# A change to a kernel

A Trainium2 kernel in Tile. Each change is traced through the code before it is run; then its result is given, and at the end why.

## The inputs

From the reference program:

~~~python
kernel_name = 'mk_gnn_ffn_d1_gnn_r8_61fc6c'
~~~

The reference program's inputs, by name, type and shape:

~~~text
x: float32 [384, 1024]
src: int32 [12288]
dst: int32 [12288]
edge_type_5: int32 [12288]
L0_gnn_edge_type_weights: float32 [4]
L0_gnn_wq: float32 [1024, 1024]
L0_gnn_bq: float32 [1024]
L0_gnn_wk: float32 [1024, 1024]
L0_gnn_bk: float32 [1024]
L0_gnn_wv: float32 [1024, 1024]
L0_gnn_bv: float32 [1024]
L0_gnn_wiq: float32 [1024, 1024]
L0_gnn_biq: float32 [1024]
L0_gnn_wik: float32 [1024, 1024]
L0_gnn_bik: float32 [1024]
L0_gnn_wiv: float32 [1024, 1024]
L0_gnn_biv: float32 [1024]
L0_gnn_wo: float32 [1024, 1024]
L0_gnn_bo: float32 [1024]
L0_ffn_w1_w: float32 [512, 1024]
L0_ffn_w1_s: float32 [512]
L0_ffn_w2_w: float32 [512, 1024]
L0_ffn_w2_s: float32 [512]
L0_ffn_h1_w: float32 [512, 512]
L0_ffn_h1_s: float32 [512]
L0_ffn_h2_w: float32 [512, 512]
L0_ffn_h2_s: float32 [512]
L0_ffn_w3_w: float32 [1024, 512]
L0_ffn_w3_s: float32 [1024]
~~~

## The kernel

This version passes the check below.

~~~python
from contextlib import ExitStack
import concourse.bass as bass
import concourse.tile as tile
from concourse import mybir
from concourse.masks import make_identity
from concourse._compat import with_exitstack
FP = mybir.dt.float32
FR = mybir.dt.float32r
BF = mybir.dt.bfloat16
HF = mybir.dt.float16
I32 = mybir.dt.int32
U16 = mybir.dt.uint16
AF = mybir.ActivationFunctionType
ALU = mybir.AluOpType
N = 384
F = 1024
FH = 512
E = 12288
H = 16
D = 64
P = 128
NT = N // P
KF = F // P
KH = FH // P
NCOL = E // P
HN = N // 2
HK = KF // 2
DEEP = 2
AHEAD = 3
CHUNK = 8
CELLS = N * N
EPS = 1e-5
FAR = 1e30
BQ, BK, BV, BIQ, BIK, W1S, W2S, H1S, H2S = 0, 8, 16, 24, 32, 40, 44, 48, 52
NVEC = 56
@with_exitstack
def gnn_ffn_kernel(ctx: ExitStack, tc: tile.TileContext, x, edges, etw, vecs, rows,
                   wq, wiq, wk, wik, wv, wiv, wo, w1, w2, h1, h2, w3, out):
    nc = tc.nc
    const = ctx.enter_context(tc.tile_pool(name="const", bufs=1))
    wpool = ctx.enter_context(tc.tile_pool(name="weights", bufs=4))
    act = ctx.enter_context(tc.tile_pool(name="act", bufs=1))
    stage = ctx.enter_context(tc.tile_pool(name="stage", bufs=2))
    small = ctx.enter_context(tc.tile_pool(name="small", bufs=4))
    ps_mm = ctx.enter_context(tc.tile_pool(name="ps_mm", bufs=2, space=bass.MemoryType.PSUM))
    engines = mybir.EngineType
    order = ctx.enter_context(ExitStack())
    order.enter_context(tc.manual_schedule(
        engines={engines.SP, engines.Activation, engines.DVE, engines.PE}))
    xs = act.tile([P, NT, F], FP, name="xs")
    for queue, c in ((nc.sync, slice(0, FH)), (nc.scalar, slice(FH, F))):
        queue.dma_start(xs[:, 0, c], x[:P, c])
    for t in (1, 2):
        nc.sync.dma_start(xs[:, t, :], x[t * P:(t + 1) * P, :])
    ed = const.tile([P, 3, NCOL], I32, name="ed")
    nc.scalar.dma_start(ed, edges)
    wt = const.tile([P, 4], FP, name="wt")
    vec = const.tile([P, NVEC], FP, name="vec")
    row = const.tile([P, 2, F], FP, name="row")
    def load_small():
        nc.sync.dma_start(vec, vecs)
        nc.sync.dma_start(wt, bass.AP(tensor=etw.tensor, offset=etw.offset, ap=[[0, P], [1, 4]]))
    def load_rows(at, first, n):
        nc.sync.dma_start(row[:, at:at + n, :], bass.AP(
            tensor=rows.tensor, offset=rows.offset + first * F, ap=[[0, P], [F, n], [1, F]]))
    def load_w(name, parts, rounded=False, between=None):
        w = wpool.tile([P, 8 * FH], FR if rounded else FP, tag="w", name=name)
        views, at = [], 0
        for src, c0, c1 in parts:
            k, n = src.shape[0] // P, c1 - c0
            v = w[:, at:at + k * n].rearrange("p (k n) -> p k n", k=k)
            queue = nc.gpsimd if rounded else nc.sync
            cuts = (0, n // 2, n) if between else (0, n)
            for a, b in zip(cuts, cuts[1:]):
                tc.keep_in_program_order(queue.dma_start(
                    v[:, :, a:b], src[:, c0 + a:c0 + b].rearrange("(k p) n -> p k n", p=P)))
                if a == 0 and between:
                    between()
            views.append(v)
            at += k * n
        return views
    ident = const.tile([P, P], FP, name="ident")
    make_identity(nc, ident)
    eps = const.tile([P, 1], FP, name="eps")
    nc.vector.memset(eps, EPS)
    ones = const.tile([P, 1], FP, name="ones")
    nc.vector.memset(ones, 1.0)
    negw = const.tile([P, 4], FP, name="negw")
    biks = const.tile([P, KF], FP, name="biks")
    nmask = const.tile([P, NT, N], FP, name="nmask")
    def statistics(t, st, i):
        nc.vector.bn_stats(st[:, i, :], xs[:, t, i * FH:(i + 1) * FH])
    def moments(t, st=None):
        if st is None:
            st = small.tile([P, 2, 6], FP, name="st")
            for i in range(2):
                statistics(t, st, i)
        mv = small.tile([P, 2], FP, name="mv")
        nc.vector.bn_aggr(mv, st.rearrange("p a b -> p (a b)"))
        sd = small.tile([P, 1], FP, name="sd")
        nc.scalar.activation(sd, mv[:, 1:2], AF.Sqrt, bias=eps, scale=1.0)
        rs = small.tile([P, 1], FP, name="rs")
        nc.vector.reciprocal(rs, sd)
        mr = small.tile([P, 1], FP, name="mr")
        nc.vector.scalar_tensor_tensor(mr, mv[:, 0:1], -1.0, rs, op0=ALU.mult, op1=ALU.mult)
        return mv, rs, mr
    def layernorm(t, xn, st=None):
        mv, rs, mr = moments(t, st)
        nc.vector.tensor_scalar(xn[:, :FH], xs[:, t, :FH], mv[:, 0:1], rs,
                                op0=ALU.subtract, op1=ALU.mult)
        nc.scalar.activation(xn[:, FH:], xs[:, t, FH:], AF.Identity, bias=mr, scale=rs)
    def matmul_T(w, src, o):
        nk = w.shape[1]
        ps = ps_mm.tile([P, 512], FP, tag="mm", name="ps")
        for k in range(nk):
            nc.tensor.matmul(ps[:, :N], lhsT=w[:, k, o * P:(o + 1) * P], rhs=src[:, k, :],
                             start=(k == 0), stop=(k == nk - 1))
        return ps[:, :N]
    def matmul_R(w, src, t):
        nk = w.shape[1]
        ps = ps_mm.tile([P, 512], FP, tag="mm", name="ps")
        for k in range(nk):
            nc.tensor.matmul(ps[:, :w.shape[2]], lhsT=src[:, k, t * P:(t + 1) * P], rhs=w[:, k, :],
                             start=(k == 0), stop=(k == nk - 1))
        return ps[:, :w.shape[2]]
    halves = lambda name, w: [(f"{name}{i}", [(w, i * FH, (i + 1) * FH)]) for i in range(2)]
    plan = (halves("wq", wq) + halves("wiq", wiq) + halves("wv", wv) + halves("wiv", wiv)
            + halves("wk", wk) + halves("wik", wik) + halves("wo", wo))
    ffn = [("w1", [(w1, 0, FH)]), ("w2", [(w2, 0, FH)]),
           ("h12", [(h1, 0, FH), (h2, 0, FH)]), ("w3", [(w3, 0, F)])]
    early = []
    queue = []
    def prefetch(between=None):
        if plan:
            queue.append(load_w(*plan.pop(0), between=between))
    prefetch(load_small)
    pieces = [(w, i) for w in (w1, w2, h1, h2, w3)
              for i in range(w.shape[0] * w.shape[1] // (P * F))]
    lows = const.tile([P, len(pieces)], FP, name="lows")
    def inspect(raws):
        for raw in raws:
            at = lows.shape[1] - len(pieces)
            w, i = pieces.pop(0)
            nc.sync.dma_start(raw, bass.AP(tensor=w.tensor, offset=w.offset + i * P * F,
                                           ap=[[F, P], [1, F]]))
            low = raw.bitcast(U16).rearrange("p (f two) -> p f two", two=2)[:, :, 0]
            nc.scalar.activation(low, low, AF.Copy, accum_out=lows[:, at:at + 1])
    q2T = act.tile([P, KF, N], FP, name="q2T")
    xT = act.tile([P, KF, N], FP, tag="xT", name="xT")
    with tc.tile_pool(name="edge", bufs=1) as ep, tc.tile_pool(name="krow", bufs=2) as krp, \
            tc.tile_pool(name="table", bufs=1, space=bass.MemoryType.DRAM) as dram:
        tab = dram.tile([CELLS + DEEP * P, 1], FP, name="tab")
        keyd = dram.tile([NCOL, P], FP, name="keyd")
        nc.gpsimd.memset(nmask, 0.0)
        for t in range(NT):
            nc.gpsimd.affine_select(nmask[:, t, :], nmask[:, t, :], pattern=[[1, N]], base=-t * P,
                                    channel_multiplier=-1, compare_op=ALU.not_equal, fill=1.0)
        jp = ep.tile([P, DEEP * P], I32, name="jp")
        nc.gpsimd.iota(jp, pattern=[[1, DEEP * P]], base=0, channel_multiplier=-1)
        spare = ep.tile([P, CHUNK], FP, name="spare")
        nc.gpsimd.iota(spare, pattern=[[0, CHUNK // DEEP], [P, DEEP]], base=CELLS,
                       channel_multiplier=1, allow_small_or_imprecise_dtypes=True)
        later = jp.bitcast(FP)
        bare = ep.tile([P, NT, N], FP, name="bare")
        edf = ep.tile([P, 2, NCOL], FP, name="edf")
        key = ep.tile([P, NCOL], FP, name="key")
        keyr = ep.tile([NCOL, P], FP, name="keyr")
        sp = ep.tile([P, 4, 4], FP, name="sp")
        sts = [small.tile([P, 2, 6], FP, name="st") for _ in range(NT)]
        mvs, sds, rss, mrs, xn = {}, {}, {}, {}, {}
        wide, narrow = slice(0, FH), slice(FH, F)
        def warm(n):
            pt = ps_up.tile([P, 4, P], FP, tag="up", name="pw")
            for i in range(n):
                nc.tensor.transpose(pt[:, i % 4, :], ident, ident)
        def deviation(t):
            mvs[t] = small.tile([P, 2], FP, name="mv")
            nc.vector.bn_aggr(mvs[t], sts[t].rearrange("p a b -> p (a b)"))
            sds[t] = small.tile([P, 1], FP, name="sd")
            nc.scalar.activation(sds[t], mvs[t][:, 1:2], AF.Sqrt, bias=eps, scale=1.0)
        def scales(t):
            rss[t] = small.tile([P, 1], FP, name="rs")
            nc.vector.reciprocal(rss[t], sds[t])
            mrs[t] = small.tile([P, 1], FP, name="mr")
            nc.vector.scalar_tensor_tensor(mrs[t], mvs[t][:, 0:1], -1.0, rss[t],
                                           op0=ALU.mult, op1=ALU.mult)
            xn[t] = stage.tile([P, F], FP, tag="stage", name="xn")
        def normal(t):
            nc.vector.tensor_scalar(xn[t][:, wide], xs[:, t, wide], mvs[t][:, 0:1], rss[t],
                                    op0=ALU.subtract, op1=ALU.mult)
            nc.scalar.activation(xn[t][:, narrow], xs[:, t, narrow], AF.Identity, bias=mrs[t],
                                 scale=rss[t])
        pts = {}
        def turned(t):
            for g in range(2):
                pts[t, g] = ps_up.tile([P, 4, P], FP, tag="up", name="pt")
                for i in range(4):
                    k = 4 * g + i
                    nc.tensor.transpose(pts[t, g][:, i, :], xn[t][:, k * P:(k + 1) * P], ident)
        def evicted(t, g, copy):
            copy(xT[:, 4 * g:4 * g + 4, t * P:(t + 1) * P], pts.pop((t, g)))
        with tc.tile_pool(name="ps_up", bufs=5, space=bass.MemoryType.PSUM) as ps_up:
            warm(24)
            statistics(0, sts[0], 0)
            statistics(0, sts[0], 1)
            deviation(0)
            statistics(1, sts[1], 0)
            scales(0)
            normal(0)
            turned(0)
            warm(10)
            statistics(1, sts[1], 1)
            deviation(1)
            evicted(0, 0, nc.scalar.copy)
            statistics(2, sts[2], 0)
            scales(1)
            normal(1)
            evicted(0, 1, nc.scalar.copy)
            turned(1)
            statistics(2, sts[2], 1)
            deviation(2)
            nc.vector.tensor_copy(edf, ed[:, 0:2, :])
            scales(2)
            normal(2)
            evicted(1, 0, nc.scalar.copy)
            nc.vector.scalar_tensor_tensor(key, edf[:, 0, :], float(N), edf[:, 1, :],
                                           op0=ALU.mult, op1=ALU.add)
            turned(2)
            kt = ps_mm.tile([P, 512], FP, tag="mm", name="kt")
            nc.tensor.transpose(kt[:NCOL, :P], key, ident)
            evicted(1, 1, nc.scalar.copy)
            evicted(2, 0, nc.vector.tensor_copy)
            evicted(2, 1, nc.scalar.copy)
            nc.vector.tensor_copy(keyr, kt[:NCOL, :P])
            nc.sync.dma_start(keyd, keyr)
        nc.vector.scalar_tensor_tensor(sp[:, 0, :], wt, -1.0, wt, op0=ALU.mult, op1=ALU.max)
        nc.scalar.activation(sp[:, 1, :], sp[:, 0, :], AF.Exp, scale=-1.0)
        nc.scalar.activation(sp[:, 2, :], sp[:, 1, :], AF.Ln, bias=1.0, scale=1.0)
        nc.vector.tensor_scalar(later, jp, 0.0, None, op0=ALU.is_gt)
        nc.vector.tensor_scalar(bare, nmask, 0.0, FAR, op0=ALU.is_equal, op1=ALU.mult)
        nc.vector.scalar_tensor_tensor(sp[:, 3, :], wt, 0.0, sp[:, 2, :], op0=ALU.max, op1=ALU.add)
        nc.vector.tensor_scalar(negw, sp[:, 3, :], -1.0, None, op0=ALU.mult)
        nc.vector.scalar_tensor_tensor(bare, nmask, negw[:, 3:4], bare, op0=ALU.mult, op1=ALU.add)
        cells = tab[:CELLS, 0].rearrange("(t p m) -> p t m", t=NT, p=P)
        cnt = ep.tile([P, NCOL], FP, name="cnt")
        cell = ep.tile([P, NCOL], I32, name="cell")
        val = ep.tile([P, NCOL], FP, name="val")
        def values():
            ty = ep.tile([P, NCOL], I32, name="ty")
            nc.vector.tensor_scalar(ty, ed[:, 2, :], 3.0, None, op0=ALU.add)
            ty3 = ep.tile([P, NCOL], I32, name="ty3")
            nc.vector.tensor_single_scalar(ty3, ty, 3, op=ALU.bitwise_and)
            for j in range(4):
                vj = ep.tile([P, NCOL], FP, tag="vj", name="vj")
                nc.vector.tensor_scalar(vj if j else val, ty3, float(j), negw[:, j:j + 1],
                                        op0=ALU.is_equal, op1=ALU.mult)
                if j:
                    nc.vector.tensor_add(val, val, vj)
        def keys(c0):
            n = min(CHUNK + DEEP - 1, NCOL - c0)
            kr = krp.tile([P, CHUNK + DEEP - 1, P], FP, tag="kr", name="kr")
            src = keyd[c0:c0 + n, :]
            nc.sync.dma_start(kr[:, :n, :], bass.AP(tensor=src.tensor, offset=src.offset,
                                                    ap=[[0, P], [P, n], [1, P]]))
            return kr.rearrange("p c j -> p (c j)")
        def targets(c0, krf):
            for j in range(CHUNK):
                c = c0 + j
                w = min(DEEP, NCOL - c) * P
                jk = krp.tile([P, DEEP * P], BF, tag="jk", name="jk")
                nc.vector.scalar_tensor_tensor(jk[:, :w], krf[:, j * P:j * P + w], key[:, c:c + 1],
                                               later[:, :w], op0=ALU.is_equal, op1=ALU.mult,
                                               accum_out=cnt[:, c:c + 1])
            s = slice(c0, c0 + CHUNK)
            lost = krp.tile([P, CHUNK], FP, tag="lost", name="lost")
            nc.vector.scalar_tensor_tensor(lost, cnt[:, s], 0.0, spare, op0=ALU.is_gt, op1=ALU.mult)
            nc.vector.tensor_tensor(cell[:, s], key[:, s], lost, op=ALU.max)
        sent = []
        def after(ins, earlier):
            tc.add_manual_dep(ins, earlier.name, mybir.DependencyInfo(
                mybir.DependencyClass.Sync, mybir.DependencyReason.DATA), reason="table")
        def scatter(c0):
            for c in range(c0, c0 + CHUNK):
                i = nc.gpsimd.indirect_dma_start(
                    out=tab, in_=val[:, c:c + 1], in_offset=None,
                    out_offset=bass.IndirectOffsetOnAxis(ap=cell[:, c:c + 1], axis=0)).ins
                for other in sent[-DEEP + 1:]:
                    tc.declare_no_dep(i, other, reason="no cell in common")
                if len(sent) >= DEEP:
                    after(i, sent[-DEEP])
                sent.append(i)
        nc.vector.tensor_scalar(biks, vec[:, BIK:BIK + KF], -0.125, None, op0=ALU.mult)
        krs = [keys(0)]
        nc.sync.dma_start(cells, bare)
        def chunk():
            c0 = len(sent)
            if c0 + CHUNK < NCOL:
                krs.append(keys(c0 + CHUNK))
            targets(c0, krs.pop(0))
            if c0 == 0:
                values()
            scatter(c0)
        def project(src, name, bias):
            dst = act.tile([P, KF, N], FP, tag="t", name=name, bufs=2)
            for half in range(2):
                (w,) = queue.pop(0)
                for i in range(4):
                    o = 4 * half + i
                    ps = matmul_T(w, src, i)
                    nc.scalar.activation(dst[:, o, :], ps, AF.Identity, bias=bias[:, o:o + 1])
                prefetch()
            return dst
        def minus(to, a, b):
            nc.vector.tensor_tensor(to, a, b, op=ALU.subtract)
        def row_sums(src, tag):
            sums = act.tile([P, 4, HK, HN], FP, tag=tag, name="sums")
            s1, s2, s3, s4 = (sums[:, i] for i in range(4))
            (a11, a12), (a21, a22) = ([src[:, k:k + HK, r:r + HN] for k in (0, HK)]
                                      for r in (0, HN))
            minus(s3, a11, a21)
            nc.vector.tensor_add(s1, a21, a22)
            minus(s2, s1, a11)
            minus(s4, a12, s2)
            return s1, s2, s3, s4
        def blocks(at=0):
            left, right = queue[at][0], queue[at + 1][0]
            return left[:, :HK, :], right[:, :HK, :], left[:, HK:, :], right[:, HK:, :]
        def third(at=0):
            b11, b12, b21, b22 = blocks(at)
            t3 = tp.tile([P, HK, FH], FP, tag="t3", name="t3")
            minus(t3, b22, b12)
            return t3
        def first():
            b11, b12, b21, b22 = blocks()
            minus(b12, b12, b11)
        def product(w, x):
            ps = [ps_st.tile([P, 2, 256], FP, tag="st", name="ps") for _ in range(2)]
            for o in range(4):
                for k in range(HK):
                    nc.tensor.matmul(ps[o // 2][:, o % 2, :HN], lhsT=w[:, k, o * P:(o + 1) * P],
                                     rhs=x[:, k, :], start=(o % 2, k) == (0, 0),
                                     stop=(o % 2, k) == (1, HK - 1))
            return [p[:, :, :HN] for p in ps]
        def project_fast(src, sums, t3, dst, bias, beside):
            b11, b12, b21, b22 = blocks()
            s1, s2, s3, s4 = sums
            a11, a12, a22 = src[:, :HK, :HN], src[:, HK:, :HN], src[:, HK:, HN:]
            c11, c12, c21, c22 = (dst[:, o:o + HK, r:r + HN] for r, o in
                                  ((0, 0), (0, HK), (HN, 0), (HN, HK)))
            def plus(to, ps, more):
                for p in range(2):
                    o = slice(2 * p, 2 * p + 2)
                    nc.vector.tensor_add(to[:, o, :], ps[p], more[:, o, :])
            def finish(to, ps, more, column):
                for o in range(4):
                    nc.vector.scalar_tensor_tensor(
                        to[:, o, :], ps[o // 2][:, o % 2, :], bias[:, column + o:column + o + 1],
                        more[:, o, :], op0=ALU.add, op1=ALU.add)
            m1 = product(b11, a11)
            for p in range(2):
                nc.scalar.copy(c11[:, 2 * p:2 * p + 2, :], m1[p])
            beside[0]()
            m7 = product(t3, s3)
            nc.vector.tensor_add(b11, b11, t3)
            beside[1]()
            m6 = product(b11, s2)
            plus(c12, m6, c11)
            plus(c21, m7, c12)
            m2 = product(b21, a12)
            beside[2]()
            finish(c11, m2, c11, 0)
            minus(b21, b21, b11)
            m5 = product(b12, s1)
            plus(c12, m5, c12)
            finish(c22, m5, c21, HK)
            beside[3]()
            finish(c12, product(b22, s4), c12, HK)
            finish(c21, product(b21, a22), c21, 0)
            for _ in range(2):
                queue.pop(0)
                prefetch()
            return dst
        nothing = lambda: None
        inputs = [*range(HK, KF), *range(HK)]
        with tc.tile_pool(name="third", bufs=1) as tp, \
                tc.tile_pool(name="ps_st", bufs=6, space=bass.MemoryType.PSUM) as ps_st:
            prefetch()
            chunk()
            prefetch()
            chunk()
            prefetch()
            sums_x = row_sums(xT, "k2T")
            chunk()
            load_rows(0, 0, 2)
            qT = project(xT, "qT", vec[:, BQ:])
            t3 = third()
            first()
            chunk()
            sums_q = row_sums(qT, "v2")
            t3s = []
            project_fast(qT, sums_q, t3, q2T, vec[:, BIQ:],
                         [nothing, chunk, chunk, lambda: t3s.append(third(2))])
            vT = act.tile([P, KF, N], FP, tag="t", name="vT", bufs=2)
            project_fast(xT, sums_x, t3s[0], vT, vec[:, BV:], [first, chunk, chunk, chunk])
            v2 = act.tile([P, NT, F], FP, tag="v2", name="v2")
            for half in range(2):
                (w,) = queue.pop(0)
                c = slice(half * FH, (half + 1) * FH)
                for t in range(NT):
                    ps = ps_st.tile([P, 512], FP, tag="st", name="ps")
                    for k in inputs:
                        nc.tensor.matmul(ps, lhsT=vT[:, k, t * P:(t + 1) * P], rhs=w[:, k, :],
                                         start=k == inputs[0], stop=k == inputs[-1])
                    nc.vector.tensor_add(v2[:, t, c], ps, row[:, 0, c])
                prefetch()
                for _ in range(2 - half):
                    chunk()
                if half == 0:
                    t3 = third(1)
            load_rows(0, 2, 1)
            read = nc.gpsimd.dma_start(nmask, cells).ins
            for i in sent[-DEEP:]:
                after(read, i)
            for t in range(NT):
                tc.keep_in_program_order(
                    nc.gpsimd.tensor_add(xs[:, t, :], xs[:, t, :], row[:, 1, :]))
            kT = act.tile([P, KF, N], FP, tag="t", name="kT", bufs=2)
            project_fast(xT, sums_x, t3, kT, vec[:, BK:], [first, nothing, nothing, nothing])
    wik = [queue.pop(0)[0] for _ in range(2)]
    wos = [queue.pop(0)[0] for _ in range(2)]
    aT = act.tile([P, KF, N], FP, tag="xT", name="aT")
    k2T = act.tile([P, KF, N], FP, tag="k2T", name="k2T")
    ps_ff = ctx.enter_context(tc.tile_pool(name="ps_ff", bufs=4, space=bass.MemoryType.PSUM))
    def bank(name="ps"):
        return ps_ff.tile([P, 512], FP, tag="ff", name=name)
    def out_steps(ps, t, half, k0, k1):
        for k in range(k0, k1):
            nc.tensor.matmul(ps, lhsT=aT[:, k, t * P:(t + 1) * P], rhs=wos[half][:, k, :],
                             start=k == 0, stop=k == KF - 1)
        return k1
    def inspect_more(trio, n=0):
        if trio:
            raw = act.tile([P, NT, F], FP, tag="t", name="raw", bufs=2)
            inspect([raw[:, i, :] for i in range(NT)])
        inspect([stage.tile([P, F], FP, tag="stage", name="raw") for _ in range(n)])
    with tc.tile_pool(name="attn", bufs=1) as ap, \
            tc.tile_pool(name="ps_pt", bufs=2, space=bass.MemoryType.PSUM) as ps_pt:
        pTs = [act.tile([P, KF, N], FP, tag="t", name="pTa", bufs=2),
               ap.tile([P, 2 * NT, N], FP, name="pTb")]
        es, dens = {}, {}
        def project_k2():
            for o in range(KF):
                ps = ps_mm.tile([P, 512], FP, tag="mm", name="ps")
                for k in inputs:
                    nc.tensor.matmul(ps[:, :N], lhsT=wik[o // 4][:, k, o % 4 * P:(o % 4 + 1) * P],
                                     rhs=kT[:, k, :], start=k == inputs[0], stop=k == inputs[-1])
                    if k == inputs[-1]:
                        nc.scalar.activation(k2T[:, o, :], ps[:, :N], AF.Identity,
                                             bias=biks[:, o:o + 1], scale=-0.125)
                        if o % 4 == 3:
                            early.append(load_w(*ffn[o // 4], rounded=True))
                    yield
        def scores(u):
            pair, t = divmod(u, NT)
            out = []
            for j in range(2):
                sc = bank("sc")
                r = slice(j * D, (j + 1) * D)
                nc.tensor.matmul(sc[:, :N], lhsT=q2T[r, pair, t * P:(t + 1) * P],
                                 rhs=k2T[r, pair, :], start=True, stop=True)
                out.append(sc)
            return out
        def exponentials(u, scs):
            t = u % NT
            es[u] = []
            dens[u] = small.tile([P, 2], FP, name="den")
            for j, sc in enumerate(scs):
                e = ap.tile([P, N], FP, tag="e", name="e", bufs=9)
                lo = small.tile([P, 1], FP, name="lo")
                nc.vector.tensor_tensor_reduce(e, sc[:, :N], nmask[:, t, :], 1.0, 3e38,
                                               op0=ALU.add, op1=ALU.min, accum_out=lo)
                nc.scalar.activation(e, e, AF.Exp, bias=lo, scale=-1.0,
                                     accum_out=dens[u][:, j:j + 1])
                es[u].append(e)
        def normalised(u):
            rd = small.tile([P, 2], FP, name="rd")
            nc.vector.reciprocal(rd, dens.pop(u))
            for j, e in enumerate(es[u]):
                nc.vector.tensor_scalar(e, e, rd[:, j:j + 1], None, op0=ALU.mult)
        def transposed(u):
            pair, t = divmod(u, NT)
            out = []
            for j, e in enumerate(es.pop(u)):
                pt = ps_pt.tile([P, NT, P], FP, tag="pt", name="pp")
                for m in range(NT):
                    nc.tensor.transpose(pt[:, m, :], e[:, m * P:(m + 1) * P], ident)
                out.append((pTs[pair % 2][:, j * NT:(j + 1) * NT, t * P:(t + 1) * P], pt))
            return out
        def weighted(pair):
            av = ps_mm.tile([P, 512], FP, tag="mm", name="av")
            for m in range(NT):
                for j in range(2):
                    h = 2 * pair + j
                    nc.tensor.matmul(av[j * D:(j + 1) * D, :N], lhsT=v2[:, m, h * D:(h + 1) * D],
                                     rhs=pTs[pair % 2][:, j * NT + m, :],
                                     start=(m == 0), stop=(m == NT - 1))
            nc.scalar.copy(aT[:, pair, :], av[:, :N])
        units = H // 2 * NT
        slots = [[0], *([u, u + 1] for u in range(1, units - 1, 2)), [units - 1]]
        loaded = small.tile([P, 1], FP, name="loaded")
        nc.scalar.activation(loaded, eps, AF.Exp)
        k2 = project_k2()
        done, pairs, left = 0, 0, (KF - AHEAD) * KF
        for _ in range(AHEAD * KF):
            next(k2)
        begun = []
        for s, new in enumerate(slots):
            old = slots[s - 1] if s else []
            scs = [scores(u) for u in new]
            for u, sc in zip(new, scs):
                exponentials(u, sc)
            if s >= 2 and max(slots[s - 2]) >= NT * pairs + NT - 1:
                weighted(pairs)
                pairs += 1
            for i in range(2):
                if i < len(old):
                    pt = transposed(old[i])
                    nc.vector.tensor_copy(*pt[0])
                    nc.scalar.copy(*pt[1])
                if i < len(new):
                    normalised(new[i])
                if i == 0:
                    share = min(7 + -(-(left - 7) * s // (len(slots) - 3)), left) - done
                    for _ in range(share):
                        next(k2)
                    done += share
                    if s >= len(slots) - 2:
                        if not begun:
                            begun.append((bank(), 0))
                        ps, k = begun.pop()
                        begun.append((ps, out_steps(ps, 0, 0, k, k + 3)))
            if s in (1, 3, 5, 7, 9, 10):
                inspect_more(False, 1)
        out_steps(begun[0][0], 0, 0, KF - 2, KF - 1)
        begun = [(begun[0][0], KF - 1), (bank(), KF - 1)]
        out_steps(begun[1][0], 0, 1, 0, KF - 2)
        pt = transposed(units - 1)
        nc.scalar.copy(*pt[0])
        nc.vector.tensor_copy(*pt[1])
        out_steps(begun[1][0], 0, 1, KF - 2, KF - 1)
        begun.append((bank(), 4))
        out_steps(begun[2][0], 1, 0, 0, 4)
        weighted(pairs)
        out_steps(begun[2][0], 1, 0, 4, KF - 1)
        begun[2] = (begun[2][0], KF - 1)
    ps_out = ctx.enter_context(tc.tile_pool(name="ps_out", bufs=2, space=bass.MemoryType.PSUM))
    xn = act.tile([P, NT, F], FP, tag="v2", name="xn")
    x2 = [act.tile([P, KF, N], FR, tag=tag, name="x2") for tag in ("q2T", "k2T")]
    def remainder(lo, full, hi):
        nc.vector.tensor_tensor(lo, full, hi.bitcast(FP), op=ALU.subtract)
    def transpose_x2(t):
        for g in range(2):
            pt = ps_out.tile([P, 4, P], FP, tag="out", name="pt")
            for i in range(4):
                k = 4 * g + i
                nc.tensor.transpose(pt[:, i, :], xn[:, t, k * P:(k + 1) * P], ident)
            hi, lo = (x[:, 4 * g:4 * g + 4, t * P:(t + 1) * P] for x in x2)
            nc.scalar.copy(hi, pt)
            remainder(lo, pt, hi)
    def multiply_out(t, half):
        ps, k = begun.pop(0) if begun else (bank(), 0)
        out_steps(ps, t, half, k, KF)
        return ps
    def add_out(ps, t, half, st):
        c = slice(half * FH, (half + 1) * FH)
        nc.vector.tensor_add(xs[:, t, c], ps, xs[:, t, c])
        statistics(t, st, half)
    inspect_more(True)
    for t in range(NT):
        st = small.tile([P, 2, 6], FP, name="st")
        add_out(multiply_out(t, 0), t, 0, st)
        if t == 2:
            fl = ps_mm.tile([P, 512], FP, tag="mm", name="fl")
            nc.tensor.matmul(fl[:1, :1], lhsT=any_low, rhs=ones, start=True, stop=True)
            flag = const.tile([1, 1], I32, name="flag")
            nc.vector.tensor_copy(flag, fl[:1, :1])
            transpose_x2(1)
        ps = multiply_out(t, 1)
        if t == 2:
            low_bits = nc.values_load(flag[0:1, 0:1], min_val=0, max_val=P)
        add_out(ps, t, 1, st)
        layernorm(t, xn[:, t, :], st)
        if t == 0:
            inspect_more(True, 1)
        elif t == 1:
            transpose_x2(0)
            inspect_more(True)
            assert not pieces
            any_low = small.tile([P, 1], FP, name="any_low")
            nc.vector.tensor_reduce(any_low, lows, axis=mybir.AxisListType.X, op=ALU.max)
            nc.vector.tensor_scalar(any_low, any_low, 1.0, None, op0=ALU.min)
    def rest(fast):
        parts = range(2 if fast else 1)
        def mm_T(ps, todo, o, rows):
            for n, (w, x, k) in enumerate(todo):
                nc.tensor.matmul(ps[:, rows], lhsT=w[:, k, o * P:(o + 1) * P], rhs=x[:, k, rows],
                                 start=n == 0, stop=n == len(todo) - 1)
        def products(w, src):
            return [(w, src[i], k) for i in parts for k in range(w.shape[1])]
        def accumulate(groups, nk):
            for k in range(nk):
                for ps, operands in groups:
                    for i in parts:
                        l, r = operands(i, k)
                        nc.tensor.matmul(ps, lhsT=l, rhs=r, start=(i, k) == (0, 0),
                                         stop=(i, k) == (len(parts) - 1, nk - 1))
        taken = []
        def bank():
            taken.append(len(taken) % 3)
            if taken[-1] == 2:
                return ps_mm.tile([P, 512], FP, tag="mm", name="ps")
            return ps_ff.tile([P, 512], FP, tag="ff", name="ps")
        if not fast:
            plan.extend(ffn)
            for _ in ffn:
                prefetch()
            (w1s,), (w2s,), h12, (w3s,) = [queue.pop(0) for _ in ffn]
            transpose_x2(NT - 1)
            x2T = [act.tile([P, KF, N], FP, tag="xT", name="x2T")]
            nc.vector.tensor_add(x2T[0], x2[0].bitcast(FP), x2[1].bitcast(FP))
        else:
            (w1s,), (w2s,) = early
            h12, (w3s,) = [load_w(*p, rounded=True) for p in ffn[2:]]
            x2T = x2
        def hidden():
            a = act.tile([P, KF, N], FR if fast else FP, tag="t", name="g", bufs=2)
            return [a[:, i * KH:(i + 1) * KH, :] for i in parts]
        g = hidden()
        order_ff = [(o, w) for o in range(KH) for w in (w1s, w2s)]
        ahead = {}
        if fast:
            two, one = slice(0, 2 * P), slice(2 * P, N)
            for n, (o, w) in enumerate(order_ff[:3]):
                if n == 2:
                    transpose_x2(NT - 1)
                ahead[o, id(w)] = bank()
                mm_T(ahead[o, id(w)], products(w, x2T), o, two)
        for o in range(KH):
            ps = []
            for w in (w1s, w2s):
                p = ahead.get((o, id(w)))
                if p is None:
                    p = bank()
                    mm_T(p, products(w, x2T), o, slice(0, N))
                else:
                    mm_T(p, products(w, x2T), o, one)
                ps.append(p[:, :N])
            sl = stage.tile([P, N], FP, tag="sl", name="sl")
            nc.scalar.activation(sl, ps[0], AF.Silu, scale=vec[:, W1S + o:W1S + o + 1])
            full = stage.tile([P, N], FP, tag="gf", name="gf") if fast else g[0][:, o, :]
            nc.vector.scalar_tensor_tensor(full, ps[1], vec[:, W2S + o:W2S + o + 1], sl,
                                           op0=ALU.mult, op1=ALU.mult)
            if fast:
                nc.scalar.copy(g[0][:, o, :], full)
                remainder(g[1][:, o, :], full, g[0][:, o, :])
        loaded = small.tile([P, 1], FP, name="loaded")
        nc.scalar.activation(loaded, eps, AF.Gelu)
        for w, s in zip(h12, (H1S, H2S)):
            g2 = hidden()
            for some in (range(3), range(3, KH)):
                ps = [(bank()[:, :N], lambda i, k, o=o: (w[:, k, o * P:(o + 1) * P], g[i][:, k, :]))
                      for o in some]
                accumulate(ps, KH)
                for o, (p, _) in zip(some, ps):
                    full = stage.tile([P, N], FP, tag="gf", name="gf") if fast else g2[0][:, o, :]
                    nc.scalar.activation(full, p, AF.Gelu, scale=vec[:, s + o:s + o + 1])
                    if fast:
                        nc.vector.tensor_copy(g2[0][:, o, :], full)
                        remainder(g2[1][:, o, :], full, g2[0][:, o, :])
            g = g2
        y = act.tile([P, NT, F], FP, tag="t", name="y", bufs=2)
        half = FH // 2
        ends = [(t, a, a + FH) for t in range(NT) for a in (0, FH)][:-1]
        ends += [(NT - 1, FH, FH + half), (NT - 1, FH + half, F)]
        for some in (ends[:3], *([e] for e in ends[3:])):
            ps = [(bank()[:, :b - a], lambda i, k, t=t, a=a, b=b: (
                g[i][:, k, t * P:(t + 1) * P], w3s[:, k, a:b])) for t, a, b in some]
            accumulate(ps, KH)
            for (t, a, b), (p, _) in zip(some, ps):
                nc.vector.tensor_mul(y[:, t, a:b], p, row[:, 0, a:b])
                nc.vector.tensor_add(y[:, t, a:b], y[:, t, a:b], xs[:, t, a:b])
                nc.sync.dma_start(out[t * P:(t + 1) * P, a:b], y[:, t, a:b])
    with tc.If(low_bits == 0, preferred_fallthrough_block=True) as exact:
        rest(True)
    with exact.Else():
        rest(False)
    order.close()
def kernel(**inputs):
    import numpy as np
    import concourse.bacc as bacc
    from concourse.bass_utils import run_bass_kernel_spmd
    a = {k: np.asarray(v) for k, v in inputs.items()}
    g = lambda n: a["L0_gnn_" + n]
    f = lambda n: a["L0_ffn_" + n]
    T = lambda w: np.ascontiguousarray(w.T)
    col = lambda v: v.reshape(-1, P).T
    ins = {
        "x": np.ascontiguousarray(a["x"]),
        "edges": np.ascontiguousarray(np.stack(
            [a[n].reshape(NCOL, P).T for n in ("src", "dst", "edge_type_5")], axis=1)),
        "etw": np.ascontiguousarray(g("edge_type_weights")),
        "vecs": np.ascontiguousarray(np.concatenate(
            [col(g(n)) for n in ("bq", "bk", "bv", "biq", "bik")]
            + [col(f(n)) for n in ("w1_s", "w2_s", "h1_s", "h2_s")], axis=1)),
        "rows": np.ascontiguousarray(np.stack([g("biv"), g("bo"), f("w3_s")])),
        **{n: T(g(n)) for n in ("wq", "wiq", "wk", "wik", "wv", "wiv", "wo")},
        **{n: T(f(n + "_w")) for n in ("w1", "w2", "h1", "h2", "w3")},
    }
    nc = bacc.Bacc("TRN2", target_bir_lowering=False, num_devices=1)
    args = [nc.dram_tensor(f"in_{n}", v.shape, mybir.dt.from_np(v.dtype), kind="ExternalInput").ap()
            for n, v in ins.items()]
    out = nc.dram_tensor("out", (N, F), FP, kind="ExternalOutput").ap()
    with tile.TileContext(nc) as tc:
        gnn_ffn_kernel(tc, *args, out)
    r = run_bass_kernel_spmd(nc, [{f"in_{n}": v for n, v in ins.items()}], core_ids=[0])
    return r.results[0]["out"]
~~~

## The check

Each version is built for the chip and then run in the instruction-level simulator with its race detector on. The run must end, and the outputs must be finite and agree with the reference within bounds. A version can fail by a data race, a semaphore race, a deadlock, NaN or inf, wrong values, a read of memory that it has not written, or a refusal by the build. The simulator fills memory that was never written with NaN and refuses most reads of bytes that still belong to an earlier tile. Tile gives a tile its slot at its first write; tiles of one tag take their slots in the order in which the code first writes them, while other ready work may be reordered; a deadlock over slots is found when the kernel is built.

## Change 1, to the kernel above

~~~diff
--- before.py
+++ after.py
@@ -25,14 +25,15 @@
 NCOL = E // P
 HN = N // 2
 HK = KF // 2
-DEEP = 2
+DEEP = 3
+FRONT = 32
 AHEAD = 3
 CHUNK = 8
 CELLS = N * N
 EPS = 1e-5
 FAR = 1e30
-BQ, BK, BV, BIQ, BIK, W1S, W2S, H1S, H2S = 0, 8, 16, 24, 32, 40, 44, 48, 52
-NVEC = 56
+BQ, BK, BV, BIQ, BIK, BIV, W1S, W2S, H1S, H2S = 0, 8, 16, 24, 32, 40, 48, 52, 56, 60
+NVEC = 64
 @with_exitstack
 def gnn_ffn_kernel(ctx: ExitStack, tc: tile.TileContext, x, edges, etw, vecs, rows,
                    wq, wiq, wk, wik, wv, wiv, wo, w1, w2, h1, h2, w3, out):
@@ -60,9 +61,9 @@
     def load_small():
         nc.sync.dma_start(vec, vecs)
         nc.sync.dma_start(wt, bass.AP(tensor=etw.tensor, offset=etw.offset, ap=[[0, P], [1, 4]]))
-    def load_rows(at, first, n):
-        nc.sync.dma_start(row[:, at:at + n, :], bass.AP(
-            tensor=rows.tensor, offset=rows.offset + first * F, ap=[[0, P], [F, n], [1, F]]))
+    def load_rows():
+        nc.sync.dma_start(row, bass.AP(tensor=rows.tensor, offset=rows.offset,
+                                       ap=[[0, P], [F, 2], [1, F]]))
     def load_w(name, parts, rounded=False, between=None):
         w = wpool.tile([P, 8 * FH], FR if rounded else FP, tag="w", name=name)
         views, at = [], 0
@@ -149,7 +150,7 @@
     xT = act.tile([P, KF, N], FP, tag="xT", name="xT")
     with tc.tile_pool(name="edge", bufs=1) as ep, tc.tile_pool(name="krow", bufs=2) as krp, \
             tc.tile_pool(name="table", bufs=1, space=bass.MemoryType.DRAM) as dram:
-        tab = dram.tile([CELLS + DEEP * P, 1], FP, name="tab")
+        tab = dram.tile([CELLS + CHUNK * P, 1], FP, name="tab")
         keyd = dram.tile([NCOL, P], FP, name="keyd")
         nc.gpsimd.memset(nmask, 0.0)
         for t in range(NT):
@@ -158,8 +159,8 @@
         jp = ep.tile([P, DEEP * P], I32, name="jp")
         nc.gpsimd.iota(jp, pattern=[[1, DEEP * P]], base=0, channel_multiplier=-1)
         spare = ep.tile([P, CHUNK], FP, name="spare")
-        nc.gpsimd.iota(spare, pattern=[[0, CHUNK // DEEP], [P, DEEP]], base=CELLS,
-                       channel_multiplier=1, allow_small_or_imprecise_dtypes=True)
+        nc.gpsimd.iota(spare, pattern=[[P, CHUNK]], base=CELLS, channel_multiplier=1,
+                       allow_small_or_imprecise_dtypes=True)
         later = jp.bitcast(FP)
         bare = ep.tile([P, NT, N], FP, name="bare")
         edf = ep.tile([P, 2, NCOL], FP, name="edf")
@@ -263,10 +264,12 @@
             nc.sync.dma_start(kr[:, :n, :], bass.AP(tensor=src.tensor, offset=src.offset,
                                                     ap=[[0, P], [P, n], [1, P]]))
             return kr.rearrange("p c j -> p (c j)")
+        def flight(c):
+            return DEEP if c < FRONT else DEEP - 1
         def targets(c0, krf):
             for j in range(CHUNK):
                 c = c0 + j
-                w = min(DEEP, NCOL - c) * P
+                w = min(flight(c + DEEP - 1), NCOL - c) * P
                 jk = krp.tile([P, DEEP * P], BF, tag="jk", name="jk")
                 nc.vector.scalar_tensor_tensor(jk[:, :w], krf[:, j * P:j * P + w], key[:, c:c + 1],
                                                later[:, :w], op0=ALU.is_equal, op1=ALU.mult,
@@ -284,10 +287,10 @@
                 i = nc.gpsimd.indirect_dma_start(
                     out=tab, in_=val[:, c:c + 1], in_offset=None,
                     out_offset=bass.IndirectOffsetOnAxis(ap=cell[:, c:c + 1], axis=0)).ins
-                for other in sent[-DEEP + 1:]:
+                for other in sent[max(c - flight(c) + 1, 0):]:
                     tc.declare_no_dep(i, other, reason="no cell in common")
-                if len(sent) >= DEEP:
-                    after(i, sent[-DEEP])
+                for other in sent[max(c - DEEP, 0):max(c - flight(c) + 1, 0)]:
+                    after(i, other)
                 sent.append(i)
         nc.vector.tensor_scalar(biks, vec[:, BIK:BIK + KF], -0.125, None, op0=ALU.mult)
         krs = [keys(0)]
@@ -312,11 +315,12 @@
             return dst
         def minus(to, a, b):
             nc.vector.tensor_tensor(to, a, b, op=ALU.subtract)
-        def row_sums(src, tag):
-            sums = act.tile([P, 4, HK, HN], FP, tag=tag, name="sums")
+        def quarters(src, n):
+            return [src[:, k:k + HK, r:r + n] for r in (0, n) for k in (0, HK)]
+        def row_sums(src, n, **place):
+            sums = act.tile([P, 4, HK, n], FP, name="sums", **place)
             s1, s2, s3, s4 = (sums[:, i] for i in range(4))
-            (a11, a12), (a21, a22) = ([src[:, k:k + HK, r:r + HN] for k in (0, HK)]
-                                      for r in (0, HN))
+            a11, a12, a21, a22 = quarters(src, n)
             minus(s3, a11, a21)
             nc.vector.tensor_add(s1, a21, a22)
             minus(s2, s1, a11)
@@ -344,7 +348,7 @@
         def project_fast(src, sums, t3, dst, bias, beside):
             b11, b12, b21, b22 = blocks()
             s1, s2, s3, s4 = sums
-            a11, a12, a22 = src[:, :HK, :HN], src[:, HK:, :HN], src[:, HK:, HN:]
+            a11, a12, a21, a22 = quarters(src, HN)
             c11, c12, c21, c22 = (dst[:, o:o + HK, r:r + HN] for r, o in
                                   ((0, 0), (0, HK), (HN, 0), (HN, HK)))
             def plus(to, ps, more):
@@ -389,43 +393,65 @@
             prefetch()
             chunk()
             prefetch()
-            sums_x = row_sums(xT, "k2T")
+            sums_x = row_sums(xT, HN, tag="k2T")
             chunk()
-            load_rows(0, 0, 2)
+            load_rows()
             qT = project(xT, "qT", vec[:, BQ:])
             t3 = third()
             first()
             chunk()
-            sums_q = row_sums(qT, "v2")
+            sums_q = row_sums(qT, HN, tag="v2")
             t3s = []
             project_fast(qT, sums_q, t3, q2T, vec[:, BIQ:],
-                         [nothing, chunk, chunk, lambda: t3s.append(third(2))])
+                         [chunk, chunk, chunk, lambda: t3s.append(third(2))])
             vT = act.tile([P, KF, N], FP, tag="t", name="vT", bufs=2)
-            project_fast(xT, sums_x, t3s[0], vT, vec[:, BV:], [first, chunk, chunk, chunk])
+            project_fast(xT, sums_x, t3s.pop(), vT, vec[:, BV:],
+                         [first, chunk, chunk, lambda: (t3s.append(third(2)), chunk())])
             v2 = act.tile([P, NT, F], FP, tag="v2", name="v2")
-            for half in range(2):
-                (w,) = queue.pop(0)
-                c = slice(half * FH, (half + 1) * FH)
-                for t in range(NT):
-                    ps = ps_st.tile([P, 512], FP, tag="st", name="ps")
-                    for k in inputs:
-                        nc.tensor.matmul(ps, lhsT=vT[:, k, t * P:(t + 1) * P], rhs=w[:, k, :],
-                                         start=k == inputs[0], stop=k == inputs[-1])
-                    nc.vector.tensor_add(v2[:, t, c], ps, row[:, 0, c])
+            (a11, a12, a21, a22), (b11, b12, b21, b22) = quarters(vT, P), blocks()
+            c11, c12, c21, c22 = (v2[:, t, c:c + FH] for t in (0, 1) for c in (0, FH))
+            def product_R(steps):
+                ps = ps_st.tile([P, 512], FP, tag="st", name="ps")
+                for i, (x, w) in enumerate(steps):
+                    nc.tensor.matmul(ps, lhsT=x, rhs=w, start=i == 0, stop=i == len(steps) - 1)
+                return ps
+            def block(x, w):
+                return product_R([(x[:, k, :], w[:, k, :]) for k in range(HK)])
+            def last_tile(half):
+                return product_R([(vT[:, k, 2 * P:], queue[half][0][:, k, :]) for k in inputs])
+            def add(to, ps, more):
+                nc.vector.tensor_add(to, ps, more)
+            t3 = t3s.pop()
+            nc.scalar.copy(c11, block(a11, b11))
+            s1, s2, s3, s4 = row_sums(vT, P, tag="t", bufs=2)
+            nc.scalar.copy(v2[:, 2, :FH], last_tile(0))
+            chunk()
+            nc.vector.tensor_add(b11, b11, t3)
+            nc.scalar.copy(v2[:, 2, FH:], last_tile(1))
+            chunk()
+            minus(b12, b22, b11)
+            m7 = block(s3, t3)
+            m6 = block(s2, b11)
+            m2 = block(a12, b21)
+            add(c12, m6, c11)
+            add(c21, m7, c12)
+            add(c11, m2, c11)
+            minus(b21, b21, b11)
+            m5 = block(s1, b12)
+            add(c12, m5, c12)
+            add(c22, m5, c21)
+            t3 = third(2)
+            add(c12, block(s4, b22), c12)
+            add(c21, block(a22, b21), c21)
+            for _ in range(2):
+                queue.pop(0)
                 prefetch()
-                for _ in range(2 - half):
-                    chunk()
-                if half == 0:
-                    t3 = third(1)
-            load_rows(0, 2, 1)
             read = nc.gpsimd.dma_start(nmask, cells).ins
             for i in sent[-DEEP:]:
                 after(read, i)
-            for t in range(NT):
-                tc.keep_in_program_order(
-                    nc.gpsimd.tensor_add(xs[:, t, :], xs[:, t, :], row[:, 1, :]))
+            biased = lambda t: lambda: nc.vector.tensor_add(xs[:, t, :], xs[:, t, :], row[:, 0, :])
             kT = act.tile([P, KF, N], FP, tag="t", name="kT", bufs=2)
-            project_fast(xT, sums_x, t3, kT, vec[:, BK:], [first, nothing, nothing, nothing])
+            project_fast(xT, sums_x, t3, kT, vec[:, BK:], [first, *(biased(t) for t in range(NT))])
     wik = [queue.pop(0)[0] for _ in range(2)]
     wos = [queue.pop(0)[0] for _ in range(2)]
     aT = act.tile([P, KF, N], FP, tag="xT", name="aT")
@@ -504,7 +530,8 @@
                     nc.tensor.matmul(av[j * D:(j + 1) * D, :N], lhsT=v2[:, m, h * D:(h + 1) * D],
                                      rhs=pTs[pair % 2][:, j * NT + m, :],
                                      start=(m == 0), stop=(m == NT - 1))
-            nc.scalar.copy(aT[:, pair, :], av[:, :N])
+            nc.scalar.activation(aT[:, pair, :], av[:, :N], AF.Identity,
+                                 bias=vec[:, BIV + pair:BIV + pair + 1])
         units = H // 2 * NT
         slots = [[0], *([u, u + 1] for u in range(1, units - 1, 2)), [units - 1]]
         loaded = small.tile([P, 1], FP, name="loaded")
@@ -687,7 +714,7 @@
                 g[i][:, k, t * P:(t + 1) * P], w3s[:, k, a:b])) for t, a, b in some]
             accumulate(ps, KH)
             for (t, a, b), (p, _) in zip(some, ps):
-                nc.vector.tensor_mul(y[:, t, a:b], p, row[:, 0, a:b])
+                nc.vector.tensor_mul(y[:, t, a:b], p, row[:, 1, a:b])
                 nc.vector.tensor_add(y[:, t, a:b], y[:, t, a:b], xs[:, t, a:b])
                 nc.sync.dma_start(out[t * P:(t + 1) * P, a:b], y[:, t, a:b])
     with tc.If(low_bits == 0, preferred_fallthrough_block=True) as exact:
@@ -710,9 +737,9 @@
             [a[n].reshape(NCOL, P).T for n in ("src", "dst", "edge_type_5")], axis=1)),
         "etw": np.ascontiguousarray(g("edge_type_weights")),
         "vecs": np.ascontiguousarray(np.concatenate(
-            [col(g(n)) for n in ("bq", "bk", "bv", "biq", "bik")]
+            [col(g(n)) for n in ("bq", "bk", "bv", "biq", "bik", "biv")]
             + [col(f(n)) for n in ("w1_s", "w2_s", "h1_s", "h2_s")], axis=1)),
-        "rows": np.ascontiguousarray(np.stack([g("biv"), g("bo"), f("w3_s")])),
+        "rows": np.ascontiguousarray(np.stack([g("bo"), f("w3_s")])),
         **{n: T(g(n)) for n in ("wq", "wiq", "wk", "wik", "wv", "wiv", "wo")},
         **{n: T(f(n + "_w")) for n in ("w1", "w2", "h1", "h2", "w3")},
     }
~~~

### Trace

1. Hunks in order.
- Constants: `DEEP` 3, `FRONT` 32, `BIV` = 40, scales move to 48..60, `NVEC` 64.
- `load_rows`: one DMA of two rows into `row`.
- `tab`: `CHUNK*P` spare cells; `spare` iota is `CELLS + p + 128*j`; `jp`, `kr`, `jk` grow with `DEEP`.
- `flight`: changes width `w` in `targets` and the edges in `scatter`.
- Body: chunk calls move; `v2` comes from a seven-product scheme; new `sums` tile on tag "t"; the `bo` add moves to VectorE.
- `weighted`: adds `biv` as bias. Final multiply reads `row[:, 1]`. Host arrays follow.

2. Host layout. `vecs` holds six 8-column vectors (48) and four 4-column ones (16), 64 in all, matching the offsets. `rows` is `bo`, `w3_s`; `biased` reads `row[:, 0, :]` (bo), the final multiply `row[:, 1, a:b]` (w3_s). One DMA writes both first. Rows of the probabilities sum to 1, so adding `biv` after the weighting is equal; partition p of `av` is feature `pair*128+p`, which is `col(biv)[p, pair]`.

3. Chunk count. Three before `project`, one after `first()`, three in the q2 call, three in the v call, two in the new block: 12 × 8 = 96 = `NCOL`. All come before `read`.

4. Scatter edges. For c < 32: no dependence on c-2, c-1, `after` c-3. For c ≥ 32: no dependence on c-1, `after` c-3 and c-2. At c = 0 both slices are empty; at c = 2 `sent[0:]` is free and `sent[0:0]` is empty. Compare width `flight(c+2)`: column 29 gives `flight(31)` = 3, covering 29..31; column 30 gives 2, covering 30, 31, and 32 waits on 29 and 30; column 31 covers 32, and 33 waits on 30, 31. Can columns three or more apart overlap? For c < 32, scatter c waits on c-3, whose `after` edges chain only within its residue class: 4 waits on 1, is free of 2 and 3, and needs order against 0. That pair has no `declare_no_dep`. The passing code has a like pair: with `DEEP` = 2, scatter 3 waits on 1 and is free of 2, which leaves 3 against 0 in the same position. The tracker's lines are not printed; the printed code removes no edge for that pair.

5. Spare cells. Free pairs are at most two columns apart, so their `j` differ modulo 8 and the spare cells are disjoint. Largest index `CELLS + 127 + 896` < `CELLS + 1024`; exact in fp32. A loser inside one column goes to a cell of its own partition, so indices stay unique, as the Trainium skill page "DMA: Bandwidth & Descriptors" demands of one indirect scatter. `keys` loads 10 columns; j = 7 reads up to 7·128 + 384 = 1280, the end of `kr`. Last chunk: n = 8, column 94 reads up to 1024, column 95 has w = 128; only loaded columns are read. `read` waits on 93, 94, 95.

6. Weight queue at the new block: `[wiv0, wiv1, wk0, wk1]`, four slots. The v call's `beside[3]` runs `third(2)` while the queue is `[wv0, wv1, wiv0, wiv1]`, giving wiv's b22 - b12. Tag "t3" has one slot; the earlier t3 was last read by `m7` and the `b11` add, both before. The later `third(2)` gives wk's t3 and follows `block(s3, t3)` and the add; the local name is rebound only after those reads. The `first` in the k call then sees `[wk0, wk1, ...]`.

7. Algebra of the new block. `last_tile(0)` reads all of wiv0 before `tensor_add(b11, b11, t3)`; `last_tile(1)` reads wiv1 before `minus(b12, b22, b11)`. With t3 = B22 - B12: b11 becomes T2 = B11 + B22 - B12, b12 becomes B22 - T2 = B12 - B11 = T1, b21 becomes B21 - T2 after `m2`. c11 = m1; c12 = m1 + m6; c21 = c12 + m7; c11 = m1 + m2; c12 += m5; c22 = c21 + m5; c12 += s4·B22; c21 += a22·(B21 - T2). This is the sequence of `project_fast`, with s1..s4 from nodes 0..127 and 128..255. `c11, c12` are tile 0, `c21, c22` tile 1, tile 2 comes from `last_tile`; all of `v2` is written. Each VectorE add has one PSUM input; each product owns a bank with `start=i == 0`. At most three banks of six are needed together.

8. Slots of tag "t", `bufs=2`. Order of first writes: qT, vT, new `sums`, kT, pTa, raw. qT's last readers are in the q2 call, so `sums` takes its slot. `sums` is 4·4·128·4 = 8192 bytes, under the 12288 of the tag. kT needs vT or `sums` released: last reads are `block(a22, b21)` and `block(s4, b22)`, both before the k call on TensorE. pTa takes the other freed slot while kT lives. The number of live tiles never passes two. Tag "v2": `sums_q` is finished in the q2 call before `c11` is written.

9. Space. Per partition `kr` goes from 4608 to 5120 bytes in two slots (+1024), `jk` from 512 to 768 in two (+512), `jp` +512, `vec` +32: about 2 KiB. The total: weights 65536; act xs, q2T, xT, k2T, v2 at 12288 each plus 24576 = 86016; const about 14400 (`row` 8192, `nmask` 4608, `ed` 1152, `ident` 512, the rest small; near 15000); stage 8192 + 3072 + 3072 = 14336; edge about 10300; krow about 11840; third 8192; small about 1000. The sum is near 212200, against 212992 usable by the Trainium skill page "SBUF — State Buffer".

10. In bytes, each tile rounded to 32. const: ed 1152, wt 32, vec 256, row 8192, ident 512, eps, ones, negw, biks 128, nmask 4608, lows 64 (16 pieces), flag 32: 14976. edge: jp 1536, spare 32, bare 4608, edf 768, key 384, keyr 512, sp 64, cnt, cell, val, ty, ty3, vj 2304: 10208. krow: 10240 + 1536 + 64 = 11840. small: st 64, and mv, sd, rs, mr, den, lo, rd, loaded, any_low at 32, times 4: 1408. Total 65536 + 86016 + 14976 + 14336 + 10208 + 11840 + 8192 + 1408 = 212512, which is 480 below 212992. It fits, if the budget is the full figure; the skill gives it only approximately.

11. `biased`. It runs in the k call, after all reads of `xs` by the first normalisation and before `add_out`; both inputs start at partition 0. The removed GpSimd adds carried only tracked dependences.

12. Weighing. No certain fault was found. Two possible ones remain: the 480-byte margin, which would refuse at build, and the unordered scatters. The riskiest new access is the triple-deep scatter at the boundary c = 30..33, closed by `for other in sent[max(c - DEEP, 0):max(c - flight(c) + 1, 0)]`. A pass is forecast.

Verdict before the run: it passes the check (chance of passing: 66 in 100).

### Result

The version passed the check.

## Why change 1 passed

A near version failed with a data race:

~~~text
RaceCondition: Single-core race (core 0)
WRITE(tab_113) without proper synchronization with prior op WRITE(tab_113) that updates DMASW0_49 to 16, but this WRITE only waited on DMASW0_49 >= 0. Both are SDMA packets (numbered per (queue, engine) ring, over the whole run, in the order their producers registered them): prior is packet #0 on SWDGE queue 0 (qPoolDynamic) engine 8; current is packet #3 on SWDGE queue 0 (qPoolDynamic) engine 0: different SDMA engines of one queue, and nothing but a waited semaphore orders packets across engines. Remedy: wait the earlier DMA's semaphore before issuing the later one, or keep every packet of on [cut]
[cut]
~~~

From that version to this one:

~~~diff
--- before.py
+++ after.py
@@ -288,6 +288,6 @@
                     out=tab, in_=val[:, c:c + 1], in_offset=None,
                     out_offset=bass.IndirectOffsetOnAxis(ap=cell[:, c:c + 1], axis=0)).ins
-                for other in sent:
-                    tc.declare_no_dep(i, other, reason="no cell in common or waited for")
+                for other in sent[max(c - flight(c) + 1, 0):]:
+                    tc.declare_no_dep(i, other, reason="no cell in common")
                 for other in sent[max(c - DEEP, 0):max(c - flight(c) + 1, 0)]:
                     after(i, other)
~~~

The weakest place is the scatter into `tab`. Two edges with one key in different columns write the same cell, and `targets` diverts the earlier one to `spare` only within `w`, at most 3 columns. Pairs further apart need ordering. The rule stands in the message: nothing but a waited semaphore orders packets across engines; the Trainium skill page "DMA: Bandwidth & Descriptors" likewise has a dependent DMA wait on the first one's completion semaphore.

`after(i, other)` names only c-3 (also c-2 from c = 32). Scatter 4 waits on 1, is free of 2 and 3, and has no manual edge to 0. `tc.manual_schedule` omits GpSimd, so nothing printed holds 4 behind 3. The line `for other in sent[max(c - flight(c) + 1, 0):]` confines `declare_no_dep` to the compared columns, which leaves the edges named by `after` in place.

The near version has `for other in sent:`, which covers every earlier scatter, those named by `after` included. Its message shows two `WRITE(tab_113)` on SWDGE engines 8 and 0, the later waiting only for `DMASW0_49 >= 0`. The earlier raises it to 16 and is likely scatter 0, since `cells` is written from `nc.sync`. The later is packet #3 of its ring: scatter 3 if each scatter puts one packet on each ring, and then `declare_no_dep` has cancelled the `after` edge to scatter 0; otherwise it is another scatter. No printed line decides. Chip behaviour: not run.

The trace in hindsight. No step that the verdict rests on is false; step 11 leaves out that the removed GpSimd adds also stood in `tc.keep_in_program_order`, so they carried more than tracked dependences. Step 4 decided it: the `declare_no_dep` range leaves out the scatters named by `after`. How scatter 4 is ordered against 0 rests on tracker lines that are not printed; the pass supports an order for the simulator, and the near version's race shows that a wider `declare_no_dep` leaves a pair unordered. Step 12 named the boundary c = 30..33 and the `after` loop as the closing line; the near version keeps that loop and still races, so the range of the `declare_no_dep` loop is also needed. Step 10's total of 212512 bytes recounts, but rested on a 32-byte rounding that the printed code does not show and on a budget that the skill page gives only approximately; the build settles that the kernel fits, not the 480-byte margin.

To carry over. When a change alters how many scatter DMAs into one table may be in flight, list for each scatter which earlier ones are declared independent, which are waited on and which are left to tracking. Check that the independent set is no wider than the columns proved to share no cell.
